# A change to a kernel

A Trainium2 kernel in raw Bass. Each change is traced through the code before it is run; then its result is given, and at the end why.

## The inputs

From the reference program:

~~~python
kernel_name = 'mk_seq_preln_d2_jaxref_r8_9b7748'
~~~

The reference program's inputs, by name, type and shape:

~~~text
L0_attn_x: float32 [1, 1024, 256]
L0_attn_Wq: float32 [256, 2048]
L0_attn_Wk: float32 [256, 2048]
L0_attn_Wv: float32 [256, 2048]
L0_attn_Wo: float32 [2048, 256]
L0_attn_betas: float32 [1, 16, 1, 128]
L0_ffn_gate_w: float32 [16, 256]
L0_ffn_w_gate_up: float32 [16, 256, 352]
L0_ffn_w_down: float32 [16, 176, 256]
L0_ffn_shared_gate_up: float32 [256, 704]
L0_ffn_shared_down: float32 [352, 256]
L1_attn_W_Q: float32 [256, 256]
L1_attn_W_K: float32 [256, 256]
L1_attn_W_V: float32 [256, 256]
L1_ffn_router_w: float32 [8, 256]
L1_ffn_gate_w: float32 [8, 176, 256]
L1_ffn_up_w: float32 [8, 176, 256]
L1_ffn_down_w: float32 [8, 256, 176]
~~~

## The kernel

This version passes the check below. Parts that the changes do not touch are left out, as marked.

~~~python
from contextlib import ExitStack
import concourse.bass as bass
from concourse import mybir
F32 = mybir.dt.float32
F32R = mybir.dt.float32r
BF16 = mybir.dt.bfloat16
ALU = mybir.AluOpType
ACT = mybir.ActivationFunctionType
AX = mybir.AxisListType
P = 128
T = 1024
D = 256
NT = T // P
KD = D // P
HALF = T // 2
TPH = NT // 2
EPS = 1e-5
H, DK, SEG = 16, 128, 64
NSEG = T // SEG
HQ = 4
NQ = H // HQ
GROUP = 2
MC = DK + 1
# ... lines 24 to 27 left out
SHARED = 2 * INTER
# ... lines 29 to 31 left out
class Norm:
    def __init__(self, nc, ctx, x, ident):
        def sb(name, shape, dt=F32):
            return ctx.enter_context(nc.sbuf_tensor(name, shape, dt))
        def sem(name):
            return ctx.enter_context(nc.semaphore(name))
# ... lines 38 to 40 left out
        xn = sb("xn", [P, NT, D])
        self.xn = [xn] * 4
# ... lines 43 to 51 left out
        for half in range(2):
# ... lines 53 to 56 left out
    def statistics(self, dve, n, half):
# ... lines 58 to 60 left out
        for j in tiles:
            dve.wait_ge(self.stats_done, NT * n + j + 1)
            dve.bn_aggr(out=self.mean_var[:, j, :], in_=self.stats[:, j, :]).then_inc(self.mean_var_done, 1)
        dve.wait_ge(self.mean_var_done, NT * n + (half + 1) * TPH)
# ... lines 65 to 67 left out
    def normalise(self, dve, n, half):
        dve.wait_ge(self.rstd_done, 2 * n + half + 1)
        for j in range(half * TPH, (half + 1) * TPH):
            dve.tensor_scalar(self.xn[n][:, j, :], self.x[:, j, :], self.mean_var[:, j, 0:1],
                              self.rstd[:, j:j + 1], ALU.subtract, ALU.mult).then_inc(self.xn_done, 1)
    def turn(self, pe, n, banks):
        for b in range(4):
            half, k = b // KD, b % KD
            pe.wait_ge(self.xn_done, NT * n + (half + 1) * TPH)
            for t in range(TPH):
                last = pe.transpose(banks[b][:, t * P:(t + 1) * P],
                                    self.xn[n][:, half * TPH + t, k * P:(k + 1) * P], self.ident[:, :])
            last.then_inc(self.xT_done, 1)
    def high(self, act, n, banks):
        for b in range(4):
            half, k = b // KD, b % KD
# ... lines 84 to 86 left out
    def low(self, dve, n, banks):
        for b in range(4):
            half, k = b // KD, b % KD
            dve.wait_ge(self.xh_done, 4 * n + b + 1)
            dve.tensor_tensor(self.xl[:, k, half * HALF:(half + 1) * HALF], banks[b][:, :],
                              fr(self.xh[:, k, half * HALF:(half + 1) * HALF]), ALU.subtract)\
               .then_inc(self.xl_done, 1)
    def wait_split(self, pe, n, half):
        pe.wait_ge(self.xl_done, 4 * n + KD * half + KD)
def split3(pe, out, stationary, moving, first, last, **kw):
    (sh, sl), (mh, ml) = stationary, moving
    pe.matmul(out, sh, mh, start=first, stop=False, **kw)
    pe.matmul(out, sh, ml, start=False, stop=False, **kw)
    return pe.matmul(out, sl, mh, start=False, stop=last, **kw)
def delta_attention(nc, outer, norm, x, ident, ident_ready, scratch, x_in, Wq, Wk, Wv, Wo, betas, mask_in):
    with ExitStack() as ctx:
        def sb(name, shape, dt=F32):
            return ctx.enter_context(nc.sbuf_tensor(name, shape, dt))
        def sem(name):
            return outer.enter_context(nc.semaphore(name))
# ... lines 107 to 109 left out
        L = [bank(f"local{i}") for i in range(2)]
        KQ = [bank(f"readings{g}") for g in range(2)]
        MM = [bank(f"memory{g}") for g in range(2)]
        xh, xl = norm.xh, norm.xl
        w_high = [sb(f"w_high{i}", [P, KD, HQ * DK], F32R) for i in range(2)]
        w_low = [sb(f"w_low{i}", [P, KD, HQ * DK], F32R) for i in range(2)]
        w_stage = norm.xn[1][:, 0:TPH, :].rearrange("p t d -> p (t d)").rearrange("p (k n) -> p k n", k=KD)
        probs = norm.xn[1][:, TPH:NT, :].rearrange("p t d -> p (t d)").rearrange("p (t c) -> p t c", c=P)
        wo = sb("wo", [P, H, D])
        ones = sb("ones", [P, 1])
        mask = sb("mask", [P, SEG])
        beta_t, beta_e = sb("beta_t", [P, H]), sb("beta_e", [P, H])
        beta, one_less_beta = sb("beta", [P, H]), sb("one_less_beta", [P, H])
        beta_q, one_less_q = sb("beta_q", [P, HQ]), sb("one_less_q", [P, HQ])
        seed_row, ones_row = sb("seed_row", [1, GROUP * MC]), sb("ones_row", [1, P])
        qT, kT = sb("qT", [P, HQ, T]), sb("kT", [P, HQ, T])
        sqk = sb("sigma", [P, HQ, NT, 4, SEG])
        skt = sb("sigma_k_tokens", [P, HQ, NT, DK])
        v = sb("v", [P, NT, HQ * DK])
        read = sb("memory_reading", [P, 2, HQ, TPH, DK])
        att = sb("attT", [P, 2, HQ, HALF])
        mz = [sb(f"memory_copy{g}", [P, GROUP, MC]) for g in range(2)]
        nr = [sb(f"denominators{g}", [P, GROUP]) for g in range(2)]
        dl = [[sb(f"minus_delta{g}{par}", [P, GROUP, MC]) for par in range(2)] for g in range(2)]
# ... lines 134 to 139 stand in the diff
        y_in = read[:, 0, :, :, :].rearrange("p h t c -> p (h t c)").rearrange("p (t d) -> p t d", d=D)
        x_loaded, mask_loaded, beta_loaded = [sem(f"x_loaded{i}") for i in range(2)], sem("mask_loaded"), sem("beta_loaded")
        w_loaded, wo_loaded = sem("w_loaded"), sem("wo_loaded")
        consts_set, beta_exp, beta_step, beta_q_set = (
            sem("consts_set"), sem("beta_exp"), sem("beta_step"), sem("beta_q_set"))
        high_done, low_done = sem("w_high_done"), sem("w_split_done")
        proj_ready, qk_copied, exp_capped, sigma_ready = (
            sem("proj_ready"), sem("qk_copied"), sem("exp_capped"), sem("sigma_ready"))
        v_copied, skt_ready, skt_copied = sem("v_copied"), sem("sigma_k_turned"), sem("sigma_k_copied")
# ... lines 149 to 154 left out
        sc_ready, masked, max_ready, shifted, exp_ready = (
            sem("scores_ready"), sem("scores_masked"), sem("max_ready"), sem("scores_shifted"), sem("exp_ready"))
        sum_ready, inv_ready, p_ready = sem("exp_sum_ready"), sem("exp_sum_inverted"), sem("probs_ready")
        pT_ready, pTs_ready, bt_ready, bt_copied = (
# ... lines 159 to 163 left out
        norm.xn[0] = att[:, 0, :, :].rearrange("p h t -> p (h t)").rearrange("p (t d) -> p t d", d=D)
        norm_banks = [*A, *L]
        STAGES, STEPS = 2 * NQ, NSEG // 2
# ... lines 167 to 172 left out
        def all_turns(engine, turn):
            turn(0, True, False)
            with engine.Fori(0, NQ - 2) as i:
                turn(i + 1, False, False)
            turn(NQ - 1, False, True)
        def w_cols(w, turn):
            return w[:, bass.ts(turn, HQ * DK)].rearrange("(k p) n -> p k n", p=P)
        with nc.Block() as block:
            @block.sync
            def _(sp):
                x_tiles = x_in.rearrange("a (t p) n -> p (a t) n", p=P)
                for t in range(2):
                    sp.dma_start(x[:, t * TPH:(t + 1) * TPH, :], x_tiles[:, t * TPH:(t + 1) * TPH, :])\
                      .then_inc(x_loaded[t], 16)
# ... lines 187 to 193 stand in the diff
                    tokens = scratch.rearrange("(b s q h m) d -> b s q h m d", b=2, s=STEPS, h=HQ, m=4)
                    sp.wait_ge(y_copied, n + 1)
# ... lines 196 to 205 stand in the diff
                    if not first:
                        store_out(it - 1, 0, 2 * it - 2)
                    if not last:
                        load_weights(Wq, it + 1, 6 * it + 6)
                        load_weights(Wk, it + 1, 6 * it + 7)
                        load_weights(Wv, it + 1, 6 * it + 8)
                    if not first:
                        store_out(it - 1, 1, 2 * it - 1)
                    if not last:
                        load_weights(Wq, it + 1, 6 * it + 9)
                        load_weights(Wk, it + 1, 6 * it + 10)
                all_turns(sp, turn)
                y_tiles = scratch.rearrange("(t p) d -> p t d", p=P)
                for half in range(2):
                    tiles = slice(half * TPH, (half + 1) * TPH)
                    store_out(NQ - 1, half, STAGES - 2 + half)
                    if half:
                        sp.wait_ge(bt_ready, 4 * STAGES)
                    else:
                        sp.wait_ge(sigma_ready, 8 * STAGES)
                    sp.dma_start(x[:, tiles, :], x_tiles[:, tiles, :]).then_inc(x_reloaded[half], 16)
                    sp.wait_ge(y_stored, 64 * (STAGES - 1 + half))
                    sp.dma_start(y_in[:, tiles, :], y_tiles[:, tiles, :]).then_inc(y_loaded[half], 16)
            @block.gpsimd
            def _(pool):
                pool.memset(ones[:, :], 1.0).then_inc(consts_set, 1)
                pool.memset(ones_row[:, :], 1.0).then_inc(consts_set, 1)
                pool.memset(seed_row[:, :], 0.0).then_inc(consts_set, 1)
                pool.wait_ge(consts_set, 3)
                pool.memset(seed_row[:, :].rearrange("p (g c) -> p g c", g=GROUP)[:, :, DK:MC], -1.0 / DK)\
# ... lines 236 to 267 stand in the diff
                pe.wait_ge(ident_ready, 2)
                norm.turn(pe, 0, norm_banks)
                def project(n, half, u, free=None):
                    b = A[u % 2]
                    if free is not None:
                        pe.wait_ge(*free)
                    if u % 4 == 0:
                        pe.wait_ge(low_done, 3 * n + u // 4 + 1)
# ... lines 276 to 279 left out
                    for k in range(KD):
                        if u < 8:
                            i, h = u // 4, u % 4
                            cols = slice(half * HALF, (half + 1) * HALF)
                            last = split3(pe, b[:, :],
                                          (w_high[i][:, k, h * DK:(h + 1) * DK], w_low[i][:, k, h * DK:(h + 1) * DK]),
                                          (xh[:, k, cols], xl[:, k, cols]), k == 0, k == KD - 1)
                        else:
                            j = half * TPH + u - 8
                            last = split3(pe, b[:, :], (xh[:, k, j * P:(j + 1) * P], xl[:, k, j * P:(j + 1) * P]),
                                          (w_high[0][:, k, :], w_low[0][:, k, :]), k == 0, k == KD - 1)
                    last.then_inc(proj_ready, 1)
                def turn_sigma_k(n, half, h):
# ... lines 293 to 298 left out
                    for t in range(TPH):
                        pe.transpose(b[:, t * P:(t + 1) * P], sqk[:, h, half * TPH + t, 2:4, :], ident[:, :])
                        last = pe.transpose(b[0:SEG, t * P:(t + 1) * P], sqk[:, h, half * TPH + t, 0, :], ident[:, :])
                    last.then_inc(skt_ready, 1)
                def seed(g):
                    pe.matmul(MM[g][:, 0:GROUP * MC], ones_row[:, :], seed_row[:, :], start=True, stop=True,
# ... lines 305 to 329 left out
                def turn_probs(n, pp, hh):
                    for t in range(TPH):
                        last = pe.transpose(L[hh][:, t * P:(t + 1) * P], probs[:, hh * TPH + t, :], ident[:, :])
                    last.then_inc(pT_ready, 1)
                def local(n, half, pp, hh):
                    h = GROUP * pp + hh
                    pe.wait_ge(pTs_ready, 4 * n + h + 1)
                    for t in range(TPH):
                        last = pe.matmul(L[hh][:, t * P:(t + 1) * P], v[:, half * TPH + t, h * DK:(h + 1) * DK],
                                         pTs[hh][:, t * P:(t + 1) * P], start=True, stop=True)
                    last.then_inc(bt_ready, 1)
                def turn_reading(half, h):
                    for t in range(TPH):
                        last = pe.transpose(L[READINGS_BANK[h]][:, t * P:(t + 1) * P], read[:, half, h, t, :], ident[:, :])
                    last.then_inc(at_ready, 1)
                def project_out(half, part):
                    rows = att[:, half, :, :].rearrange("p h t -> p (h t)")
                    for i in part:
                        last = pe.matmul(A[1][:, 0:D], rows[:, i::H], wo[:, i, :], start=(i == 0), stop=(i == H - 1))
                        if i == H - 1:
                            last.then_inc(wo_ready, 1)
                def slot(it, half, m, first, last):
                    n = 2 * it + half
                    ahead, behind = not (last and half), not (first and not half)
                    if m == 0:
                        if behind:
                            pe.wait_ge(bt_copied, 4 * n - 1)
                        scores(n, half, 0)
                    if m == 6:
                        if behind:
# ... lines 360 to 362 left out
                    if behind and m in READINGS_AT:
# ... lines 364 to 368 left out
                        elif h == 2:
                            pe.wait_ge(masked, 2 * n + 1)
                        else:
                            pe.wait_ge(att_ready, 4 * n - 4 + (h + 1) // 2)
                        turn_reading(1 - half, h)
                    if m == 8:
                        pe.wait_ge(p_ready, 2 * n + 1)
                        pe.wait_ge(masked, 2 * n + 2)
                        turn_probs(n, 0, 0)
                        if behind:
                            pe.wait_ge(att_ready, 4 * n)
                        turn_probs(n, 0, 1)
                    if m == 12:
                        pe.wait_ge(p_ready, 2 * n + 2)
                        for hh in range(2):
                            pe.wait_ge(bt_copied, 4 * n + hh + 1)
                            turn_probs(n, 1, hh)
                    if m in (10, 14):
                        for hh in range(2):
                            local(n, half, (m - 10) // 4, hh)
                    if ahead:
                        for u in PROJECT_AT.get(m, ()):
# ... lines 391 to 393 left out
                            elif u == 1 and not first:
# ... lines 395 to 398 left out
                    if behind and m in OUT_AT:
# ... lines 400 to 406 left out
                def turn(it, first, last):
                    for half in range(2):
# ... lines 409 to 411 left out
                        for at in range(STEPS):
# ... lines 413 to 418 left out
                            slot(it, half, 2 * at, first, last)
# ... lines 420 to 424 left out
                            slot(it, half, 2 * at + 1, first, last)
# ... lines 426 to 431 left out
                pe.wait_ge(consts_set, 13)
# ... lines 433 to 448 left out
            def _(act):
# ... lines 450 to 452 left out
                def copy_projection(n, half, u):
                    act.wait_ge(proj_ready, 12 * n + u + 1)
# ... lines 455 to 460 left out
                    else:
                        act.activation(v[:, half * TPH + u - 8, :], A[u % 2][:, :], ACT.Copy).then_inc(v_copied, 1)
# ... lines 463 to 471 left out
                def scale_reading(it, g, s):
                    half, pair, par = s // STEPS, s % STEPS // 2, s % 2
                    rows = slice(SEG, P) if par == 0 else slice(0, SEG)
# ... lines 475 to 479 left out
                def exp_scores(n, pp):
                    act.wait_ge(shifted, 2 * n + pp + 1)
                    act.activation(sm[:, :, :], sm[:, :, :], ACT.Exp).then_inc(exp_ready, 1)
                def copy_probs(n, pp):
                    for hh in range(2):
                        act.wait_ge(pT_ready, 4 * n + 2 * pp + hh + 1)
# ... lines 486 to 497 left out
                def slot(it, half, m, first, last):
# ... lines 499 to 504 left out
                    if m == 0 and not first:
# ... lines 506 to 514 left out
                def turn(it, first, last):
                    for half in range(2):
                        for at in range(STEPS):
# ... lines 518 to 520 left out
                            slot(it, half, 2 * at, first, last)
# ... lines 522 to 526 left out
                            slot(it, half, 2 * at + 1, first, last)
# ... lines 528 to 532 left out
                all_turns(act, turn)
                copy_out(STAGES - 2)
                copy_out(STAGES - 1)
            @block.vector
            def _(dve):
# ... lines 538 to 540 left out
                for half in range(2):
                    norm.normalise(dve, 0, half)
                norm.low(dve, 0, norm_banks)
                dve.wait_ge(beta_exp, 1)
                dve.tensor_scalar(beta_e[:, :], beta_e[:, :], 1.0, None, ALU.add).then_inc(beta_step, 1)
                dve.wait_ge(beta_step, 1)
                dve.reciprocal(beta[:, :], beta_e[:, :]).then_inc(beta_step, 1)
                dve.wait_ge(beta_step, 2)
                dve.tensor_scalar(one_less_beta[:, :], beta[:, :], -1.0, 1.0, ALU.mult, ALU.add).then_inc(beta_step, 1)
                dve.wait_ge(consts_set, 13)
                dve.wait_ge(mask_loaded, 16)
                def sigma(n, half, u):
                    i, h = u // 4, u % 4
                    dve.wait_ge(qk_copied, 8 * n + u + 1)
                    dve.tensor_scalar(e[u % 2][:, :], e[u % 2][:, :], 1.0, None, ALU.min).then_inc(exp_capped, 1)
                    dve.wait_ge(exp_capped, 8 * n + u + 1)
                    halves = [t.rearrange("p (a b c) -> p a b c", b=2, c=SEG)
                              for t in ((qT, kT)[i][:, h, half * HALF:(half + 1) * HALF], e[u % 2][:, :])]
                    for par in range(2):
                        block_at = 1 + par if i == 0 else 3 * par
                        last = dve.scalar_tensor_tensor(
                            out=sqk[:, h, half * TPH:(half + 1) * TPH, block_at, :], in0=halves[0][:, :, par, :],
                            scalar=0.0, in1=halves[1][:, :, par, :], op0=ALU.max, op1=ALU.add)
                    last.then_inc(sigma_ready, 1)
                def step(it, g, s):
                    pair, par = s // 2, s % 2
                    rows = slice(par * SEG, (par + 1) * SEG)
                    dve.wait_ge(kq_ready[g], 16 * it + s + 1)
                    both = KQ[g][:, 0:GROUP * MC].rearrange("p (h c) -> p h c", h=GROUP)
                    dve.reciprocal(nr[g][:, :], both[:, :, DK]).then_inc(nr_ready[g], 1)
# ... lines 571 to 573 left out
                    for hh in range(GROUP):
                        h = GROUP * g + hh
                        last = dve.scalar_tensor_tensor(
                            out=dl[g][par][rows, hh, 0:DK], in0=KQ[g][rows, hh * MC:hh * MC + DK],
# ... lines 578 to 584 stand in the diff
                        in1=mask[:, :].unsqueeze(1).to_broadcast([P, NT, SEG]), op0=ALU.mult, op1=ALU.add)\
# ... lines 586 to 609 stand in the diff
                    dst = att[:, half, h, :].rearrange("p (a b c) -> p a b c", b=2, c=SEG)
                    for par in range(2):
                        last = dve.scalar_tensor_tensor(
                            out=dst[:, :, par, :], in0=src[:, :, 1 - par, :], scalar=beta_q[:, h:h + 1],
                            in1=dst[:, :, par, :], op0=ALU.mult, op1=ALU.add)
                    last.then_inc(att_ready, 1)
                def set_beta(it):
                    dve.tensor_scalar(beta_q[:, :], beta[:, bass.ts(it, HQ)], 1.0, None, ALU.mult)
                    dve.tensor_scalar(one_less_q[:, :], one_less_beta[:, bass.ts(it, HQ)], 1.0, None, ALU.mult)\
                       .then_inc(beta_q_set, 1)
                def slot(it, half, m, first, last):
                    n = 2 * it + half
                    ahead, behind = not (last and half), not (first and not half)
                    if ahead:
                        for u in PROJECT_AT.get(m - 2, ()):
                            if u < 8:
                                sigma(n + 1, 1 - half, u)
# ... lines 627 to 639 stand in the diff
                    for half in range(2):
                        dve.wait_ge(v_copied, 8 * it + 4 * half + 4)
                        for at in range(STEPS):
                            for g in range(2):
                                step(it, g, half * STEPS + at)
                                slot(it, half, 2 * at + g, first, last)
                for u in range(8):
                    sigma(0, 0, u)
                dve.wait_ge(beta_step, 3)
                all_turns(dve, turn)
                dve.wait_ge(beta_q_set, NQ)
                for h in range(HQ):
                    add_reading(STAGES - 1, 1, h)
                for half in range(2):
                    tiles = slice(half * TPH, (half + 1) * TPH)
# ... lines 655 to 659 left out
                    norm.normalise(dve, 1, half)
def experts_layer(nc, outer, norm, x, ident, ident_ready, tag, experts, w, shared, out=None):
    with ExitStack() as ctx:
        def sb(name, shape, dt=F32):
            return ctx.enter_context(nc.sbuf_tensor(f"{name}_{tag}", shape, dt))
        def sem(name):
            return outer.enter_context(nc.semaphore(f"{name}_{tag}"))
# ... lines 667 to 670 left out
        before = [("shared", j, min(P, SHARED - j * P)) for j in range(-(-SHARED // P))] if shared else []
        peeled = 2 + n_tiles % 2
        before += [("expert", j, P) for j in range(peeled)]
        turns = (n_tiles - peeled) // 2
        nb = len(before)
# ... lines 676 to 683 left out
        stage = [sb(f"stage{i}", [P, 3, D]) for i in range(2)]
# ... lines 685 to 687 left out
        router = sb("router", [P, KD, E])
        router_high, router_low = sb("router_high", [P, KD, E], F32R), sb("router_low", [P, KD, E], F32R)
# ... lines 690 to 692 left out
        s, s2, comb = sb("route", [P, NT, E]), sb("route2", [P, NT, E]), sb("combine", [P, NT, E])
# ... lines 694 to 726 left out
        with nc.Block() as block:
            @block.sync
            def _(sp):
                def load(par, kind, j, rows):
                    gate, up, down = tile_sources(kind, j, rows)
                    for i, src in ((0, gate), (1, up)):
                        dst = stage[par][:, i, :].rearrange("p (k n) -> p k n", k=KD)[:, :, 0:rows]
                        sp.dma_start(dst, src.rearrange("(k p) n -> p k n", p=P)).then_inc(loaded[par], 16)
                    sp.dma_start(stage[par][0:rows, 2, :], down).then_inc(loaded[par], 16)
                sp.dma_start(router[:, :, :], w["router"].rearrange("(k p) e -> p k e", p=P))\
                  .then_inc(router_loaded, 16)
                sp.dma_start(rank[:, :], w["rank"]).then_inc(rank_loaded, 16)
                for q in range(nb):
                    if q == 2:
                        sp.dma_start(spread32[:, :], w["spread"]).then_inc(spread_loaded, 16)
                    if q >= 2:
                        sp.wait_ge(split_done, q - 1)
                    load(par_of[q], *before[q])
                with sp.Fori(0, turns) as i:
                    for a in range(2):
                        sp.wait_ge(split_done, 2 * i + nb + a - 1)
                        load(a, "expert", 2 * i + peeled + a, P)
                if out is not None:
                    for half in range(2):
                        tiles = slice(half * TPH, (half + 1) * TPH)
                        sp.wait_ge(added, 2 * half + 2)
                        sp.dma_start(out.rearrange("a (t p) n -> p (a t) n", p=P)[:, tiles, :], x[:, tiles, :])\
                          .then_inc(stored, 16)
                    sp.wait_ge(stored, 32)
            @block.gpsimd
            def _(pool):
# ... lines 758 to 760 left out
                def split(par, n):
                    pool.tensor_tensor(w_high[par][:, :, :], stage[par][:, :, :],
                                       ones[:, 0:1].unsqueeze(2).to_broadcast([P, 3, D]), ALU.mult)\
                        .then_inc(high_done, 1)
                    pool.wait_ge(high_done, n)
                    pool.tensor_tensor(w_low[par][:, :, :], stage[par][:, :, :], fr(w_high[par][:, :, :]),
                                       ALU.subtract).then_inc(split_done, 1)
# ... lines 768 to 773 left out
                pool.tensor_tensor(router_low[:, :, :], router[:, :, :], fr(router_high[:, :, :]),
                                   ALU.subtract).then_inc(router_split, 1)
# ... lines 776 to 887 left out
            def _(act):
# ... lines 889 to 900 left out
                def silu(n, half, rows):
                    act.wait_ge(g_ready, n + 1)
                    act.activation(sg[half][0:rows, :], G[0:rows, :], ACT.Silu).then_inc(silu_done, 1)
                def high(n, half, rows, again=True, weighted=True):
# ... lines 905 to 910 left out
                    act.activation(h_high[half][0:rows, :], ht[half][0:rows, :], ACT.Copy).then_inc(hh_done, 1)
# ... lines 912 to 938 left out
            def _(dve):
# ... lines 940 to 966 left out
                def softmax_to_exp():
                    step(dve.tensor_reduce(m[0][:, :], s[:, :, :], AX.X, ALU.max))
                    dve.tensor_tensor(s[:, :, :], s[:, :, :], wide(m[0]), ALU.subtract).then_inc(to_exp, 1)
# ... lines 970 to 979 left out
                def weigh(n, half):
                    dve.wait_ge(h1_done, n + 1)
                    dve.wait_ge(c_ready, n + 1 - shared_units)
                    dve.tensor_tensor(ht[half][:, :], ht[half][:, :], (C, R)[half][:, :], ALU.mult).then_inc(h_done, 1)
                def low(n, half, rows):
                    dve.wait_ge(hh_done, n + 1)
                    dve.tensor_tensor(h_low[half][0:rows, :], ht[half][0:rows, :], fr(h_high[half][0:rows, :]),
                                      ALU.subtract).then_inc(hl_done, 1)
# ... lines 988 to 997 left out
                if shared:
                    softmax_to_exp()
                    for n in range(1, with_routing):
# ... lines 1001 to 1007 left out
                        if n == 3:
                            step(dve.tensor_tensor(best[0][:, :, :], best[0][:, :, :], best[1][:, :, :], ALU.add))
                            step(dve.tensor_tensor(comb[:, :, :], s[:, :, :], best[0][:, :, :], ALU.mult))
                            parts_of_combine()
                    begun = with_routing
                else:
# ... lines 1014 to 1016 left out
                    dve.tensor_tensor(second_less_best[:, :], m[2][:, :], m[0][:, :], ALU.subtract).then_inc(to_exp, 1)
# ... lines 1018 to 1021 left out
                    step(dve.tensor_tensor(comb[:, :, :], best[0][:, :, :], wide(m[1]), ALU.mult))
# ... lines 1023 to 1028 left out
                for n in range(begun, 2 * nb):
                    unit(n, n % 2, rows_of(n // 2), before[n // 2][0] == "expert")
                with dve.Fori(0, turns) as i:
                    for c in range(4):
                        unit(4 * i + 2 * nb + c, c % 2, P, True)
                for half in range(2):
                    dve.wait_ge(down_done, 2 * total - 1 + half)
                    for b in (2 * half, 2 * half + 1):
                        dve.tensor_tensor(x[:, 2 * b:2 * b + 2, :], x[:, 2 * b:2 * b + 2, :],
                                          acc[b][:, :].rearrange("p (t d) -> p t d", t=2), ALU.add).then_inc(added, 1)
# ... lines 1039 to 1044 stand in the diff
        def sb(name, shape, dt=F32):
            return ctx.enter_context(nc.sbuf_tensor(f"{name}_r", shape, dt))
        def sem(name):
            return outer.enter_context(nc.semaphore(f"{name}_r"))
        B = [ctx.enter_context(nc.psum_tensor(f"bank{i}_r", [P, HALF], F32)) for i in range(8)]
        xh, xl = norm.xh, norm.xl
        w_stage = [sb(f"w_stage{i}", [P, KD, D]) for i in range(3)]
        w_high = [sb(f"w_high{i}", [P, KD, D], F32R) for i in range(3)]
        w_low = [sb(f"w_low{i}", [P, KD, D], F32R) for i in range(3)]
# ... lines 1054 to 1057 left out
        turned = [sb(f"turned{i}", [P, KD, HALF]) for i in range(2)]
        qk_high = [sb(f"{n}_high", [P, KD, T], F32R) for n in "qk"]
        qk_low = [sb(f"{n}_low", [P, KD, T], F32R) for n in "qk"]
        v = sb("v", [P, NT, D])
        att = [sb(f"att{i}", [P, T - i * P]) for i in range(NT)]
        w_loaded = [sem(f"{n}_loaded") for n in ("w_q", "w_k", "w_v")]
        tables_loaded, decay_loaded, ones_set = sem("tables_loaded"), sem("decay_loaded"), sem("ones_set")
        high_done, w_split = sem("w_high_done"), sem("w_split")
        proj_ready, prod_done, turn_done = sem("proj_ready"), sem("products_done"), sem("turn_done")
# ... lines 1067 to 1071 left out
        chunks = [(i, c, min(HALF, T - c)) for i in range(NT) for c in range(i * P, T, HALF)]
        chunks_to = [sum(1 for c in chunks if c[0] <= i) for i in range(NT)]
        with nc.Block() as block:
            @block.sync
            def _(sp):
                for i, w in enumerate((W_Q, W_K, W_V)):
                    sp.dma_start(w_stage[i][:, :, :], w.rearrange("(k p) n -> p k n", p=P)).then_inc(w_loaded[i], 16)
                for i, t in enumerate(tables):
                    sp.dma_start(cos_sin[:, i, :], t).then_inc(tables_loaded, 16)
                sp.dma_start(decay[:, :], decay_in).then_inc(decay_loaded, 16)
            @block.gpsimd
            def _(pool):
                pool.memset(ones[:, :], 1.0).then_inc(ones_set, 1)
                pool.wait_ge(ones_set, 1)
                for i in range(3):
                    pool.wait_ge(w_loaded[i], 16)
# ... lines 1088 to 1091 left out
                    pool.tensor_tensor(w_low[i][:, :, :], w_stage[i][:, :, :], fr(w_high[i][:, :, :]),
                                       ALU.subtract).then_inc(w_split, 1)
# ... lines 1094 to 1102 left out
            def _(pe):
                pe.wait_ge(ident_ready, 2)
                norm.turn(pe, 2, B[0:4])
                for u, (qk, half) in enumerate(units):
# ... lines 1107 to 1109 left out
                    for c in range(KD):
# ... lines 1111 to 1114 left out
                        last.then_inc(proj_ready, 1)
# ... lines 1116 to 1170 left out
            def _(dve):
# ... lines 1172 to 1174 left out
                def products(u):
                    qk, half = units[u]
                    cols = slice(half * HALF, (half + 1) * HALF)
                    even, odd = unit_banks[u]
                    cos, sin = cos_sin[:, 2 * qk, cols], cos_sin[:, 2 * qk + 1, cols]
                    dve.wait_ge(proj_ready, 2 * u + 2)
                    if u >= 2:
                        dve.wait_ge(turn_done, 2 * u - 2)
                    for part, (a, b) in enumerate(((even, odd), (odd, even))):
                        dve.tensor_tensor(prod[u % 2][:, 2 * part, :], a[:, :], cos, ALU.mult)
                        dve.tensor_tensor(prod[u % 2][:, 2 * part + 1, :], b[:, :], sin, ALU.mult).then_inc(prod_done, 1)
                def low(u):
                    qk, half = units[u]
                    cols = slice(half * HALF, (half + 1) * HALF)
                    dve.wait_ge(qk_high_done, u + 1)
                    dve.tensor_tensor(qk_low[qk][:, :, cols], turned[u % 2][:, :, :], fr(qk_high[qk][:, :, cols]),
                                      ALU.subtract).then_inc(qk_split, 1)
# ... lines 1192 to 1196 left out
                for n, (i, c, w) in enumerate(chunks):
                    dve.wait_ge(s_ready, n + 1)
                    at = c - i * P
                    dve.tensor_tensor(att[i][:, at:at + w], B[n % 4][:, 0:w], decay[:, at:at + w], ALU.mult)\
                       .then_inc(att_done, 1)
                for b in range(4):
                    dve.wait_ge(out_ready, b + 1)
                    dve.tensor_tensor(x[:, 2 * b:2 * b + 2, :], x[:, 2 * b:2 * b + 2, :],
                                      B[4 + b][:, :].rearrange("p (t d) -> p t d", t=2), ALU.add).then_inc(added, 1)
# ... lines 1206 to 1212 stand in the diff
        ident = outer.enter_context(nc.sbuf_tensor("ident", [P, P], F32))
        ident_ready = outer.enter_context(nc.semaphore("ident_ready"))
        norm = Norm(nc, outer, x, ident)
# ... lines 1216 to 1234 left out
def shape_constants(np):
    s = np.arange(P)[:, None] % SEG
    tables = {"causal_mask": np.where(np.arange(SEG)[None, :] <= s, 0.0, -LARGE)}
# ... lines 1238 to 1281 left out
~~~

## The check

Each version is built for the chip and then run in the instruction-level simulator with its race detector on. The run must end, and the outputs must be finite and agree with the reference within bounds. A version can fail by a data race, a semaphore race, a deadlock, NaN or inf, wrong values, a read of memory that it has not written, or a refusal by the build. The simulator fills memory that was never written with NaN and refuses most reads of bytes that still belong to an earlier tile. The race detector takes semaphore waits and drains, with what follows from them, as order. Queue order serves between TensorE's matmuls and transposes, except in the row-tile case below; on another engine it does not order a compute instruction's write after an earlier compute instruction's read, whatever the distance. It also counts as data races, when nothing orders them, two engines on one PSUM bank and 32-partition quadrant, reads included; two matmuls from different row tiles of one tiling mode into one bank and quadrant; and two Pool instructions in which different Q7 cores both read or both write the same 16 partitions, the cores being counted from each operand's start partition. A wait on an engine's compute instruction covers its earlier compute instructions. Most reads of SBUF or PSUM bytes last written under another tensor's name are refused, padding included.

## Change 1, to the kernel above

~~~diff
--- before.py
+++ after.py
@@ -134,6 +134,7 @@
         sm = sb("scores", [P, NT, SEG])
         mx, ssum, rs = sb("score_max", [P, NT]), sb("exp_sum", [P, NT]), sb("exp_sum_inverse", [P, NT])
         y_out = sb("out_rows", [P, D])
+        at_start = [v[:, TPH + 2 * i:TPH + 2 * i + 2, :] for i in range(2)]
         x_space = x[:, :, :].rearrange("p t d -> p (t d)")
         e = [x_space[:, i * HALF:(i + 1) * HALF] for i in range(2)]
         pTs = [x_space[:, (2 + i) * HALF:(3 + i) * HALF] for i in range(2)]
@@ -187,7 +188,7 @@
                 sp.dma_start(w_stage[:, :, :], w_cols(Wq, 0)).then_inc(w_loaded, 16)
                 sp.dma_start(mask[:, :], mask_in).then_inc(mask_loaded, 16)
                 sp.dma_start(beta_t[:, :], betas).then_inc(beta_loaded, 16)
-                def load_weights(w, turn, splits):
+                def load_weights(w, turn, splits, w_stage=w_stage):
                     sp.wait_ge(low_done, splits)
                     sp.dma_start(w_stage[:, :, :], w_cols(w, turn)).then_inc(w_loaded, 16)
                 def store_out(it, half, n):
@@ -196,10 +197,11 @@
                     for h in range(HQ):
                         sp.dma_start(tokens[half, :, bass.ds(it, 1), h, :, :],
                                      y_out[32 * h:32 * h + 32, :]).then_inc(y_stored, 16)
-                load_weights(Wk, 0, 1)
+                sp.wait_ge(w_loaded, 16)
+                sp.dma_start(at_start[0][:, :, :], w_cols(Wk, 0)).then_inc(w_loaded, 16)
+                load_weights(Wv, 0, 1, at_start[1])
                 sp.dma_start(wo[:, :, :], Wo.rearrange("(i p) n -> p i n", p=P)).then_inc(wo_loaded, 16)
-                load_weights(Wv, 0, 2)
-                load_weights(Wq, 0, 3)
+                load_weights(Wq, 0, 2)
                 load_weights(Wk, 0, 4)
                 def turn(it, first, last):
                     load_weights(Wv, it, 6 * it + 5)
@@ -236,32 +238,61 @@
                     .then_inc(consts_set, 1)
                 norm.set_power(pool)
                 norm.invert(pool, 0)
-                for g in range(2):
-                    for par in range(2):
-                        rows = slice(par * SEG, (par + 1) * SEG)
-                        pool.wait_ge(consts_set, 4 + 2 * (2 * g + par))
-                        pool.memset(dl[g][par][:, :, :], 0.0).then_inc(consts_set, 1)
-                        pool.wait_ge(consts_set, 5 + 2 * (2 * g + par))
-                        pool.memset(dl[g][par][rows, :, DK:MC], -1.0).then_inc(consts_set, 1)
-                pool.wait_ge(consts_set, 12)
-                pool.memset(probs[:, :, :], 0.0).then_inc(consts_set, 1)
                 one = ones[:, 0:1].unsqueeze(2).to_broadcast([P, KD, HQ * DK])
-                def split(i, n):
+                def split(i, n, w_stage=w_stage):
                     pool.wait_ge(w_loaded, 16 * n)
                     pool.tensor_tensor(w_high[i][:, :, :], w_stage[:, :, :], one, ALU.mult).then_inc(high_done, 1)
                     pool.wait_ge(high_done, n)
                     pool.tensor_tensor(w_low[i][:, :, :], w_stage[:, :, :], fr(w_high[i][:, :, :]),
                                        ALU.subtract).then_inc(low_done, 1)
+                def set_constants():
+                    for g in range(2):
+                        for par in range(2):
+                            rows = slice(par * SEG, (par + 1) * SEG)
+                            pool.wait_ge(consts_set, 4 + 2 * (2 * g + par))
+                            pool.memset(dl[g][par][:, :, :], 0.0).then_inc(consts_set, 1)
+                            pool.wait_ge(consts_set, 5 + 2 * (2 * g + par))
+                            pool.memset(dl[g][par][rows, :, DK:MC], -1.0).then_inc(consts_set, 1)
+                    pool.wait_ge(consts_set, 12)
+                    pool.memset(probs[:, :, :], 0.0).then_inc(consts_set, 1)
+                def shift_scores(n):
+                    pool.wait_ge(max_ready, n + 1)
+                    pool.tensor_tensor(sm[:, :, :], sm[:, :, :], mx[:, :].unsqueeze(2).to_broadcast([P, NT, SEG]),
+                                       ALU.subtract).then_inc(shifted, 1)
+                def probabilities(n, before=True):
+                    pool.wait_ge(inv_ready, n + 1)
+                    if before:
+                        pool.wait_ge(pT_ready, 2 * n)
+                    for par in range(2):
+                        rows = slice(par * SEG, (par + 1) * SEG)
+                        last = pool.tensor_tensor(probs[rows, :, par * SEG:(par + 1) * SEG], sm[rows, :, :],
+                                                  rs[rows, :].unsqueeze(2).to_broadcast([SEG, NT, SEG]), ALU.mult)
+                    last.then_inc(p_ready, 1)
+                def stage(n, first=False, value_weights=True, key_weights=True):
+                    shift_scores(2 * n)
+                    if value_weights:
+                        pool.wait_ge(proj_ready, 12 * n + 16)
+                        split(0, 3 * n + 6)
+                    probabilities(2 * n, not first)
+                    shift_scores(2 * n + 1)
+                    probabilities(2 * n + 1)
+                    if key_weights:
+                        pool.wait_ge(proj_ready, 12 * n + 24)
+                        split(0, 3 * n + 7)
+                        split(1, 3 * n + 8)
                 split(0, 1)
-                split(1, 2)
+                split(1, 2, at_start[0])
+                set_constants()
                 pool.wait_ge(proj_ready, 4)
-                split(0, 3)
-                with pool.Fori(0, STAGES - 1) as i:
-                    pool.wait_ge(proj_ready, 12 * i + 12)
-                    split(0, 3 * i + 4)
-                    split(1, 3 * i + 5)
-                    pool.wait_ge(proj_ready, 12 * i + 16)
-                    split(0, 3 * i + 6)
+                split(0, 3, at_start[1])
+                pool.wait_ge(proj_ready, 12)
+                split(0, 4)
+                split(1, 5)
+                stage(0, True)
+                with pool.Fori(0, STAGES - 3) as i:
+                    stage(i + 1)
+                stage(STAGES - 2, False, True, False)
+                stage(STAGES - 1, False, False, False)
                 norm.invert(pool, 1)
             @block.tensor
             def _(pe):
@@ -578,7 +609,9 @@
                             scalar=nr[g][rows, hh:hh + 1], in1=v[rows, pair, h * DK:(h + 1) * DK],
                             op0=ALU.mult, op1=ALU.subtract)
                     last.then_inc(dl_ready[g], 1)
-                def mask_scores(n):
+                def mask_scores(n, before):
+                    if before:
+                        dve.wait_ge(p_ready, n)
                     dve.wait_ge(sc_ready, n + 1)
                     dve.scalar_tensor_tensor(
                         out=sm[:, :, :], in0=L[0][:, :].rearrange("p (a c) -> p a c", a=NT), scalar=SCORE_SCALE,
@@ -586,24 +619,11 @@
                        .then_inc(masked, 1)
                     dve.wait_ge(masked, n + 1)
                     dve.tensor_reduce(mx[:, :], sm[:, :, :], AX.X, ALU.max).then_inc(max_ready, 1)
-                def shift_scores(n):
-                    dve.wait_ge(max_ready, n + 1)
-                    dve.tensor_tensor(sm[:, :, :], sm[:, :, :], mx[:, :].unsqueeze(2).to_broadcast([P, NT, SEG]),
-                                      ALU.subtract).then_inc(shifted, 1)
                 def sum_exp(n):
                     dve.wait_ge(exp_ready, n + 1)
                     dve.tensor_reduce(ssum[:, :], sm[:, :, :], AX.X, ALU.add).then_inc(sum_ready, 1)
                     dve.wait_ge(sum_ready, n + 1)
                     dve.reciprocal(rs[:, :], ssum[:, :]).then_inc(inv_ready, 1)
-                def probabilities(n, before):
-                    dve.wait_ge(inv_ready, n + 1)
-                    if before:
-                        dve.wait_ge(pT_ready, 2 * n)
-                    for par in range(2):
-                        rows = slice(par * SEG, (par + 1) * SEG)
-                        last = dve.tensor_tensor(probs[rows, :, par * SEG:(par + 1) * SEG], sm[rows, :, :],
-                                                 rs[rows, :].unsqueeze(2).to_broadcast([SEG, NT, SEG]), ALU.mult)
-                    last.then_inc(p_ready, 1)
                 def add_reading(n, half, h):
                     dve.wait_ge(at_ready, 4 * n + h + 1)
                     src = L[READINGS_BANK[h]][:, :].rearrange("p (a b c) -> p a b c", b=2, c=SEG)
@@ -627,13 +647,9 @@
                     if behind and m - 1 in READINGS_AT:
                         add_reading(n - 1, 1 - half, READINGS_AT[m - 1])
                     if m in (1, 7):
-                        mask_scores(2 * n + m // 7)
-                    if m in (3, 8):
-                        shift_scores(2 * n + m // 8)
+                        mask_scores(2 * n + m // 7, behind or m == 7)
                     if m in (5, 10):
                         sum_exp(2 * n + m // 10)
-                    if m in (6, 11):
-                        probabilities(2 * n + m // 11, behind or m == 11)
                     if m == 7 and not half:
                         set_beta(it)
                 def turn(it, first, last):
@@ -1039,6 +1055,8 @@
                     if out is None:
                         dve.wait_ge(added, 2 * half + 2)
                         norm.statistics(dve, N + 1, half)
+                if out is None:
+                    for half in range(2):
                         norm.normalise(dve, N + 1, half)
 def retention(nc, outer, norm, x, ident, ident_ready, W_Q, W_K, W_V, tables, decay_in):
     with ExitStack() as ctx:
@@ -1206,7 +1224,8 @@
                     if b % 2:
                         dve.wait_ge(added, b + 1)
                         norm.statistics(dve, 3, b // 2)
-                        norm.normalise(dve, 3, b // 2)
+                for half in range(2):
+                    norm.normalise(dve, 3, half)
 def build(nc, ins, out):
     with ExitStack() as outer:
         x = outer.enter_context(nc.sbuf_tensor("x", [P, NT, D], F32))
~~~

### Trace

1. Hunks in order.
 - (a) `at_start`: two views of `v`, tiles 4:6 and 6:8.
 - (b) `load_weights` takes a destination.
 - (c) The first loads: Wk goes to `at_start[0]` behind `w_loaded` 16, Wv to `at_start[1]` behind `low_done` 1, Wq to `w_stage` behind `low_done` 2, Wk to `w_stage` behind 4. All increment `w_loaded`.
 - (d) Pool: the memsets move after split 2; `shift_scores` and `probabilities` arrive; the `stage` loop replaces the split loop. It touches `sm`, `mx`, `rs`, `probs`, `w_high`, `w_low`.
 - (e) DVE: `mask_scores` gains a `p_ready` wait, and the shift and probability ops go.
 - (f) The experts and retention tails normalise after both statistics halves.

2. Views. `v` is `[P, NT, HQ * DK]` = [128, 8, 512], so each `at_start` is [128, 2, 512], the shape of `w_stage` (k=2, n=512) and of `w_high[i]`. `split` takes the view it is given: Wq from `w_stage`, Wk from `at_start[0]`, Wv from `at_start[1]`. Each `at_start` is DMA-written under the name `v`. The shapes and names close.

3. Does ACT overwrite `at_start` too soon? `v[:, half * TPH + u - 8, :]` writes tiles 0..3 for n=0 and tiles 4..7 for n=1. The n=1 write waits for `proj_ready` 12+9 = 21. PE's `project` waits at u=8 for `low_done` 3·1+2+1 = 6, after split 3. That closes it. The second Wq overwrites `w_stage` behind `low_done` 2, after split 1 has read it. The last Wk waits for `low_done` 4, after split 4. Both close.

4. Counts on `w_loaded` in the old start: Wk was issued after `low_done` 1, Wv after 2, Wq after 3, Wk after 4. Pool reaches `low_done` n only after `pool.wait_ge(w_loaded, 16 * n)`. So with load n+1 issued, loads 1..n had landed, and only one DMA on this semaphore was ever in flight.

5. The same count in the new start.
 - Wq issued: total 16. `sp.wait_ge(w_loaded, 16)` passes, so Wq has landed.
 - Wk issued into `at_start[0]`: total 32.
 - `load_weights(Wv, 0, 1, at_start[1])` executes `sp.wait_ge(low_done, 1)`. `low_done` 1 comes from `split(0, 1)`, whose only load wait is `w_loaded` 16. It says nothing about Wk.
 - Wv issued: total 48, with Wk possibly in flight.
 Pool then runs `split(1, 2, at_start[0])` with `pool.wait_ge(w_loaded, 32)`. Can increments other than Wk's meet it? Wk gives up to 16 and Wv up to 16 beyond the first 16; for example 10 from Wk and 6 from Wv reach 32.

6. Does queue order rescue step 5? Both DMAs are issued from SP. The Trainium skill's DMA page says completion is not FIFO per issuing engine, and that two in-flight DMAs on one semaphore can pass a wait before the first has landed. No semaphore other than `w_loaded` follows Wk. The suspicion stands: the wait for 32 can be met by different increments.

7. The next trip: the second Wq is issued after `low_done` 2. That implies the 32 wait was passed, not that Wv has landed. Pool's `split(0, 3, at_start[1])` waits for 48, which Wv and Wq (total 64) can meet together. It is the same fault. At Wk behind `low_done` 4, split 4 has waited for 64, the full total of all issued loads, so the serial scheme resumes there.

8. The memset move. `set_constants` follows split 2 and waits for nothing from PE. `consts_set` goes 4, 5, 6 ... 12, 13 with the same waits as before. The shifted-row memsets (`rows` = 64:128) are each followed by a wait: `dl[0][1]` reaches 8 and the next memset waits for 8; `dl[1][1]` reaches 12 and `probs` waits for 12. DVE and PE wait for 13. No cycle appears.

9. `sm` chain for index 0: DVE masks (`masked` 1), reduces (`max_ready` 1), Pool shifts (`shifted` 1), ACT exponentiates (`exp_ready` 1), DVE sums and inverts (`inv_ready` 1), Pool writes `probs` (`p_ready` 1). The mask of index 1 waits for `p_ready` 1 before overwriting `sm` and `mx`, and `rs` follows later in that chain. A middle index 6 waits for `p_ready` 6. `probs` reuse waits for `pT_ready` 2n. The data order closes. All Pool operands are in SBUF, so they are legal.

10. Split numbers: stage 0 uses 6, 7, 8. `Fori(0, 5)` gives stages 1..5 with splits 9..23. Stage 6 uses 24 at `proj_ready` 88. Stage 7 uses none. The old loop ended at 3·6+6 = 24. Equal. Whether `proj_ready` 12n+16 arrives before PE's m=8 wait on `p_ready` rests on `PROJECT_AT`, which is left out.

11. Q7 cores: `probabilities` with par=1 starts at partition 64, so cores 0..3 serve 64..127, while the low `tensor_tensor` of `split(0, 3n+6)` just before it has cores 4..7 on those partitions. In stage 0, Pool's wait between them is `inv_ready`. Its chain needs only the earlier `shifted`, not `low_done` 3n+6. The Trainium skill's GPSIMD page says consecutive Pool instructions are no barrier between cores. By the check's rule on 16-partition groups this is a second fault, a data race, if the rule ignores bytes; the wait after each shifted memset fits that reading. It comes later, in stage 0, well after the start loads.

12. Tails: normalising after both statistics halves keeps `rstd_done` 2n+half+1 behind the statistics it needs, and both halves of `xn_done` still come in order. This closes.

13. Ranking: the first fault met is the shared `w_loaded` count at the wait for 32, missing an order between Wk's landing and Wv's issue on every schedule. It repeats at 48. The unordered Pool core pair in stage 0 comes after it. The forecast is a semaphore race at the start loads, with a Pool data race as the next candidate.

Verdict before the run: it fails with a semaphore race (chance of passing: 12 in 100).

### Result

The version failed with a semaphore race.

~~~text
SemaphoreRace: SP (I-80) increments semaphore 114:w_loaded from 32 to 48 and is not ordered after Pool (I-237)'s wait for it >= 32, which can be met by SP (I-78) (incremented it to 32) and also by this update: on hardware the wait may pass after either.
~~~

## Trying a fix

Step 5 found it: I-78 is Wk's load to 32, I-80 Wv's to 48, unordered against I-237, the wait in `split(1, 2, at_start[0])`. Step 7's wait for 48 needs the same order. Step 11's Pool pair, and `probabilities` before `split(0, 3 * n + 7)`, need completion waits.

~~~diff
--- before.py
+++ after.py
@@ -200,6 +200,8 @@
                 sp.wait_ge(w_loaded, 16)
                 sp.dma_start(at_start[0][:, :, :], w_cols(Wk, 0)).then_inc(w_loaded, 16)
+                sp.wait_ge(w_loaded, 32)
                 load_weights(Wv, 0, 1, at_start[1])
                 sp.dma_start(wo[:, :, :], Wo.rearrange("(i p) n -> p i n", p=P)).then_inc(wo_loaded, 16)
+                sp.wait_ge(w_loaded, 48)
                 load_weights(Wq, 0, 2)
                 load_weights(Wk, 0, 4)
@@ -269,4 +271,5 @@
                                                   rs[rows, :].unsqueeze(2).to_broadcast([SEG, NT, SEG]), ALU.mult)
                     last.then_inc(p_ready, 1)
+                    pool.wait_ge(p_ready, n + 1)
                 def stage(n, first=False, value_weights=True, key_weights=True):
                     shift_scores(2 * n)
@@ -274,4 +277,5 @@
                         pool.wait_ge(proj_ready, 12 * n + 16)
                         split(0, 3 * n + 6)
+                        pool.wait_ge(low_done, 3 * n + 6)
                     probabilities(2 * n, not first)
                     shift_scores(2 * n + 1)
~~~

SP now issues Wv after 32 and the second Wq after 48, so each increment follows those that Pool's waits count. The waits on `low_done` and `p_ready` follow their own Pool increments, so they add no cycle, and they order the core pairs around partitions 64 to 127. What remains open is whether the left-out `PROJECT_AT` lets `proj_ready` 12n+16 arrive before PE and DVE need `p_ready`; a deadlock there is the main risk. Chance of passing: 80 in 100.

The patched version passed the check.

The pass bears out the two `w_loaded` waits together, a cure at the cost of flight overlap between Wk, Wv and the second Wq; it was not run on a chip. No run tested the wait for 48 alone, or the `low_done` and `p_ready` waits alone. "`probabilities` before `split(0, 3 * n + 7)`, need completion waits" guesses at the left-out `PROJECT_AT`: `proj_ready` 12n+24 may already follow PE's wait for `p_ready` 2n+2.

## Why change 1 failed

The rule that decides is this: between DMA loads on one semaphore, an increment that a wait did not count is safe only if it is ordered after that wait or after the increments that the wait counted. The Trainium skill's DMA page gives the hardware reason: up to 16 engines finish independently, so two loads in flight can add up to a count while part of the first is missing. The fault is real on a chip, since `split(1, 2, at_start[0])` could then read stale bytes. Before the change, each next load was issued only after a split had waited for the full earlier total.

The trace in hindsight. Steps 4 to 6 decided it, and they hold. The repeat at 48 in step 7 is sound by the code, but was not run to a message; the patched version closes it with its own wait. The Pool core fault of step 11 was not reached either and stays likely for the failing version: no printed line makes `inv_ready` follow the last `tensor_tensor` of `split`, though the parts of PE and ACT that are left out could. In the patched version `pool.wait_ge(low_done, 3 * n + 6)` stands between them. Step 10 left the timing of `proj_ready` to the unprinted `PROJECT_AT`. The patched version keeps the wait for 12n + 16 and ran to its end, so that order does not deadlock there.

To carry over. When a change issues DMA loads earlier on a counting semaphore, take each wait on that semaphore and check that every load it does not count is issued after that wait has passed, or after the loads it counts are known to have landed, for example by a wait for the same total in the issuing engine. Loads that are all counted by the same wait may be in flight together. Where the order is missing, add such a wait before the issue or give the loads separate semaphores.
